# Starting credits on the residual and output-store semaphores of layer 0 and on the output-store and state-transpose semaphores of layer 1, with the waits on them renumbered

A Trainium2 kernel in raw Bass, reviewed for correctness before it was run.

## The reference

~~~python
import numpy as np
import jax
import jax.numpy as jnp
def _softmax(x, axis=-1):
    return jax.nn.softmax(x, axis=axis)
def _gelu(x):
    return jax.nn.gelu(x, approximate=True)
def _silu(x):
    return jax.nn.silu(x)
def _sigmoid(x):
    return jax.nn.sigmoid(x)
def _layernorm(x, axis=-1, eps=1e-05):
    m = jnp.mean(x, axis=axis, keepdims=True)
    v = jnp.var(x, axis=axis, keepdims=True)
    return (x - m) / jnp.sqrt(v + eps)
def _scatter_add(tgt, idx, src, axis=0):
    return tgt.at[idx].add(src)
def _segment_sum(src, seg, n):
    return jax.ops.segment_sum(src, seg, n)
kernel_name = 'mk_recurrent_d2_jaxref_r8_737e60'
def setup_inputs(seed: int=0):
    np.random.seed(seed)
    _w = jnp.asarray
    def _L0_attn_setup():
        import jax, jax.numpy as jnp
        import numpy as np
        from jax import lax
        B, S, H = (8, 512, 128)
        key = jax.random.key(seed)
        ks = jax.random.split(key, 9)
        x = jax.random.normal(ks[0], (B, S, H), dtype=jnp.float32)
        time_decay = jax.random.normal(ks[1], (H,), dtype=jnp.float32) * 0.01
        time_mix_k = jnp.ones((H,), dtype=jnp.float32) * 0.5
        time_mix_v = jnp.ones((H,), dtype=jnp.float32) * 0.5
        time_mix_r = jnp.ones((H,), dtype=jnp.float32) * 0.5
        sc = 1.0 / np.sqrt(H)
        Wk = jax.random.uniform(ks[2], (H, H), jnp.float32, -sc, sc)
        Wv = jax.random.uniform(ks[3], (H, H), jnp.float32, -sc, sc)
        Wr = jax.random.uniform(ks[4], (H, H), jnp.float32, -sc, sc)
        Wo = jax.random.uniform(ks[5], (H, H), jnp.float32, -sc, sc)
        return {'x': x, 'time_decay': time_decay, 'time_mix_k': time_mix_k, 'time_mix_v': time_mix_v, 'time_mix_r': time_mix_r, 'Wk': Wk, 'Wv': Wv, 'Wr': Wr, 'Wo': Wo}
    _L0_attn_in = _L0_attn_setup()
    def _L0_ffn_setup():
        import jax, jax.numpy as jnp
        import numpy as np
        D, H, O, E, TOPK = (128, 512, 128, 8, 2)
        B, S = (4, 128)
        key = jax.random.key(seed)
        ks = jax.random.split(key, 12)
        std = 0.02
        return {'hidden_states': jax.random.normal(ks[0], (B, S, D), dtype=jnp.float32), 'norm_weight': jnp.ones((D,), dtype=jnp.float32), 'router_w': jax.random.normal(ks[1], (E, D), dtype=jnp.float32) * std, 'sw1': jax.random.normal(ks[2], (D, H), dtype=jnp.float32) * (1.0 / np.sqrt(D)), 'sb1': jnp.zeros((H,), dtype=jnp.float32), 'sw2': jax.random.normal(ks[3], (H, O), dtype=jnp.float32) * (1.0 / np.sqrt(H)), 'sb2': jnp.zeros((O,), dtype=jnp.float32), 'ew1': jax.random.normal(ks[4], (E, D, H), dtype=jnp.float32) * (1.0 / np.sqrt(D)), 'eb1': jnp.zeros((E, H), dtype=jnp.float32), 'ew2': jax.random.normal(ks[5], (E, H, O), dtype=jnp.float32) * (1.0 / np.sqrt(H)), 'eb2': jnp.zeros((E, O), dtype=jnp.float32)}
    _L0_ffn_in = _L0_ffn_setup()
    def _L1_attn_setup():
        import jax, jax.numpy as jnp
        import numpy as np
        import math
        D_MODEL, D_STATE, N_HEADS, DT_RANK = (128, 16, 16, 64)
        D_HEAD = D_MODEL // N_HEADS
        B, L = (2, 256)
        def _mhssm(x, A_log, Wx, Wdt, bdt, Wout, bout):
            b, l, d = x.shape
            xh = x.reshape(b, l, N_HEADS, D_HEAD)
            xp = jnp.einsum('blhd,ed->blhe', xh, Wx)
            dt_x = xp[..., :DT_RANK]
            B_x = xp[..., DT_RANK:DT_RANK + D_STATE]
            C_x = xp[..., DT_RANK + D_STATE:]
            dt = jax.nn.softplus(jnp.einsum('blhr,dr->blhd', dt_x, Wdt) + bdt)
            A = -jnp.exp(A_log)
            def step(h, inp):
                dt_t, B_t, C_t, x_t = inp
                A_bar = jnp.exp(dt_t[..., None] * A[None, :, None, :])
                h = A_bar * h + (dt_t * x_t)[..., None] * B_t[:, :, None, :]
                y_t = jnp.einsum('bhdn,bhn->bhd', h, C_t)
                return (h, y_t)
            h0 = jnp.zeros((b, N_HEADS, D_HEAD, D_STATE), dtype=x.dtype)
            inps = (jnp.moveaxis(dt, 1, 0), jnp.moveaxis(B_x, 1, 0), jnp.moveaxis(C_x, 1, 0), jnp.moveaxis(xh, 1, 0))
            _, ys = jax.lax.scan(step, h0, inps)
            y = jnp.moveaxis(ys, 0, 1).reshape(b, l, d)
            return y @ Wout.T + bout
        key = jax.random.key(seed)
        ks = jax.random.split(key, 6)
        x = jax.random.normal(ks[0], (B, L, D_MODEL), dtype=jnp.float32)
        A_log = jnp.broadcast_to(jnp.log(jnp.arange(1, D_STATE + 1, dtype=jnp.float32))[None, :], (N_HEADS, D_STATE))
        s = 1.0 / math.sqrt(D_HEAD)
        Wx = jax.random.uniform(ks[1], (DT_RANK + 2 * D_STATE, D_HEAD), minval=-s, maxval=s, dtype=jnp.float32)
        s2 = 1.0 / math.sqrt(DT_RANK)
        Wdt = jax.random.uniform(ks[2], (D_HEAD, DT_RANK), minval=-s2, maxval=s2, dtype=jnp.float32)
        dt = jnp.exp(jax.random.uniform(ks[3], (D_HEAD,)) * (math.log(0.1) - math.log(0.001)) + math.log(0.001))
        bdt = dt + jnp.log(-jnp.expm1(-dt))
        s3 = 1.0 / math.sqrt(D_MODEL)
        Wout = jax.random.uniform(ks[4], (D_MODEL, D_MODEL), minval=-s3, maxval=s3, dtype=jnp.float32)
        bout = jax.random.uniform(ks[5], (D_MODEL,), minval=-s3, maxval=s3, dtype=jnp.float32)
        return {'x': x, 'A_log': A_log, 'Wx': Wx, 'Wdt': Wdt, 'bdt': bdt, 'Wout': Wout, 'bout': bout}
    _L1_attn_in = _L1_attn_setup()
    def _L1_ffn_setup():
        import jax, jax.numpy as jnp
        import numpy as np
        TOP_K = 2
        TEMP = 0.9
        EPS = 1e-05
        B, S, D, F, E = (2, 256, 128, 512, 8)
        def _moe_forward(x, gate_w, gate_b, w1, b1, w2, b2, ln_g, ln_b):
            logits = (x @ gate_w + gate_b) / TEMP
            topk_vals, topk_idx = jax.lax.top_k(logits, TOP_K)
            keep = jax.nn.one_hot(topk_idx, E, dtype=jnp.bool_).any(-2)
            masked = jnp.where(keep, logits, -jnp.inf)
            gate_probs = jax.nn.softmax(masked, axis=-1)
            h = jnp.einsum('bsd,edf->bsef', x, w1) + b1
            h = jax.nn.gelu(h, approximate=False)
            expert_out = jnp.einsum('bsef,efd->bsed', h, w2) + b2
            out = jnp.einsum('bse,bsed->bsd', gate_probs, expert_out)
            mu = out.mean(-1, keepdims=True)
            var = out.var(-1, keepdims=True)
            out = (out - mu) / jnp.sqrt(var + EPS) * ln_g + ln_b
            return out
        key = jax.random.key(seed)
        ks = jax.random.split(key, 4)
        scale_in = 1.0 / np.sqrt(D)
        scale_ff = 1.0 / np.sqrt(F)
        return {'x': jax.random.normal(ks[0], (B, S, D), jnp.float32), 'gate_w': jax.random.normal(ks[1], (D, E), jnp.float32) * scale_in, 'gate_b': jnp.zeros((E,), jnp.float32), 'w1': jax.random.normal(ks[2], (E, D, F), jnp.float32) * scale_in, 'b1': jnp.zeros((E, F), jnp.float32), 'w2': jax.random.normal(ks[3], (E, F, D), jnp.float32) * scale_ff, 'b2': jnp.zeros((E, D), jnp.float32), 'ln_g': jnp.ones((D,), jnp.float32), 'ln_b': jnp.zeros((D,), jnp.float32)}
    _L1_ffn_in = _L1_ffn_setup()
    _d = {'L0_attn_x': _L0_attn_in['x'], 'L0_attn_time_decay': _L0_attn_in['time_decay'], 'L0_attn_time_mix_k': _L0_attn_in['time_mix_k'], 'L0_attn_time_mix_v': _L0_attn_in['time_mix_v'], 'L0_attn_time_mix_r': _L0_attn_in['time_mix_r'], 'L0_attn_Wk': _L0_attn_in['Wk'], 'L0_attn_Wv': _L0_attn_in['Wv'], 'L0_attn_Wr': _L0_attn_in['Wr'], 'L0_attn_Wo': _L0_attn_in['Wo'], 'L0_ffn_norm_weight': _L0_ffn_in['norm_weight'], 'L0_ffn_router_w': _L0_ffn_in['router_w'], 'L0_ffn_sw1': _L0_ffn_in['sw1'], 'L0_ffn_sb1': _L0_ffn_in['sb1'], 'L0_ffn_sw2': _L0_ffn_in['sw2'], 'L0_ffn_sb2': _L0_ffn_in['sb2'], 'L0_ffn_ew1': _L0_ffn_in['ew1'], 'L0_ffn_eb1': _L0_ffn_in['eb1'], 'L0_ffn_ew2': _L0_ffn_in['ew2'], 'L0_ffn_eb2': _L0_ffn_in['eb2'], 'L1_attn_A_log': _L1_attn_in['A_log'], 'L1_attn_Wx': _L1_attn_in['Wx'], 'L1_attn_Wdt': _L1_attn_in['Wdt'], 'L1_attn_bdt': _L1_attn_in['bdt'], 'L1_attn_Wout': _L1_attn_in['Wout'], 'L1_attn_bout': _L1_attn_in['bout'], 'L1_ffn_gate_w': _L1_ffn_in['gate_w'], 'L1_ffn_gate_b': _L1_ffn_in['gate_b'], 'L1_ffn_w1': _L1_ffn_in['w1'], 'L1_ffn_b1': _L1_ffn_in['b1'], 'L1_ffn_w2': _L1_ffn_in['w2'], 'L1_ffn_b2': _L1_ffn_in['b2'], 'L1_ffn_ln_g': _L1_ffn_in['ln_g'], 'L1_ffn_ln_b': _L1_ffn_in['ln_b']}
    _x0 = _d['L0_attn_x']
    _d['L0_attn_x'] = jax.random.normal(jax.random.fold_in(jax.random.key(seed), 1), (8, 512, 128), dtype=_x0.dtype)
    del _x0
    return _d
def reference(L0_attn_x, L0_attn_time_decay, L0_attn_time_mix_k, L0_attn_time_mix_v, L0_attn_time_mix_r, L0_attn_Wk, L0_attn_Wv, L0_attn_Wr, L0_attn_Wo, L0_ffn_norm_weight, L0_ffn_router_w, L0_ffn_sw1, L0_ffn_sb1, L0_ffn_sw2, L0_ffn_sb2, L0_ffn_ew1, L0_ffn_eb1, L0_ffn_ew2, L0_ffn_eb2, L1_attn_A_log, L1_attn_Wx, L1_attn_Wdt, L1_attn_bdt, L1_attn_Wout, L1_attn_bout, L1_ffn_gate_w, L1_ffn_gate_b, L1_ffn_w1, L1_ffn_b1, L1_ffn_w2, L1_ffn_b2, L1_ffn_ln_g, L1_ffn_ln_b):
    def _L0_attn_ref(x, time_decay, time_mix_k, time_mix_v, time_mix_r, Wk, Wv, Wr, Wo):
        import jax, jax.numpy as jnp
        import numpy as np
        from jax import lax
        B, S, H = (8, 512, 128)
        d = jnp.exp(-jnp.exp(time_decay))
        b, s, h = x.shape
        def step(state, xt):
            new_state = xt + state * d
            return (new_state, state)
        init = jnp.zeros((b, h), dtype=x.dtype)
        _, prev = lax.scan(step, init, jnp.swapaxes(x, 0, 1))
        prev = jnp.swapaxes(prev, 0, 1)
        k_in = x * time_mix_k + prev * (1.0 - time_mix_k)
        v_in = x * time_mix_v + prev * (1.0 - time_mix_v)
        r_in = x * time_mix_r + prev * (1.0 - time_mix_r)
        _k = jnp.einsum('bsh,oh->bso', k_in, Wk)
        v = jnp.einsum('bsh,oh->bso', v_in, Wv)
        r = jax.nn.sigmoid(jnp.einsum('bsh,oh->bso', r_in, Wr))
        out = r * jnp.einsum('bsh,oh->bso', v, Wo)
        return out
    def _L0_ffn_ref(hidden_states, norm_weight, router_w, sw1, sb1, sw2, sb2, ew1, eb1, ew2, eb2):
        import jax, jax.numpy as jnp
        import numpy as np
        D, H, O, E, TOPK = (128, 512, 128, 8, 2)
        B, S = (4, 128)
        b, s, d = hidden_states.shape
        var = jnp.mean(jnp.square(hidden_states), axis=-1, keepdims=True)
        normed = hidden_states * jax.lax.rsqrt(var + 1e-08) * norm_weight
        shared = jnp.maximum(normed @ sw1 + sb1, 0.0) @ sw2 + sb2
        flat = normed.reshape(-1, d)
        T = flat.shape[0]
        probs = jax.nn.sigmoid(flat @ router_w.T)
        scores, idx = jax.lax.top_k(probs, TOPK)
        w = scores / (jnp.sum(scores, axis=-1, keepdims=True) + 1e-06)
        comb = jnp.zeros((T, E), dtype=flat.dtype)
        comb = comb.at[jnp.arange(T)[:, None], idx].add(w)
        h = jnp.maximum(jnp.einsum('td,edh->teh', flat, ew1) + eb1[None, :, :], 0.0)
        eo = jnp.einsum('teh,eho->teo', h, ew2) + eb2[None, :, :]
        routed = jnp.einsum('teo,te->to', eo, comb)
        return shared + routed.reshape(b, s, -1)
    def _L1_attn_ref(x, A_log, Wx, Wdt, bdt, Wout, bout):
        import jax, jax.numpy as jnp
        import numpy as np
        import math
        D_MODEL, D_STATE, N_HEADS, DT_RANK = (128, 16, 16, 64)
        D_HEAD = D_MODEL // N_HEADS
        B, L = (2, 256)
        def _mhssm(x, A_log, Wx, Wdt, bdt, Wout, bout):
            b, l, d = x.shape
            xh = x.reshape(b, l, N_HEADS, D_HEAD)
            xp = jnp.einsum('blhd,ed->blhe', xh, Wx)
            dt_x = xp[..., :DT_RANK]
            B_x = xp[..., DT_RANK:DT_RANK + D_STATE]
            C_x = xp[..., DT_RANK + D_STATE:]
            dt = jax.nn.softplus(jnp.einsum('blhr,dr->blhd', dt_x, Wdt) + bdt)
            A = -jnp.exp(A_log)
            def step(h, inp):
                dt_t, B_t, C_t, x_t = inp
                A_bar = jnp.exp(dt_t[..., None] * A[None, :, None, :])
                h = A_bar * h + (dt_t * x_t)[..., None] * B_t[:, :, None, :]
                y_t = jnp.einsum('bhdn,bhn->bhd', h, C_t)
                return (h, y_t)
            h0 = jnp.zeros((b, N_HEADS, D_HEAD, D_STATE), dtype=x.dtype)
            inps = (jnp.moveaxis(dt, 1, 0), jnp.moveaxis(B_x, 1, 0), jnp.moveaxis(C_x, 1, 0), jnp.moveaxis(xh, 1, 0))
            _, ys = jax.lax.scan(step, h0, inps)
            y = jnp.moveaxis(ys, 0, 1).reshape(b, l, d)
            return y @ Wout.T + bout
        return _mhssm(x, A_log, Wx, Wdt, bdt, Wout, bout)
    def _L1_ffn_ref(x, gate_w, gate_b, w1, b1, w2, b2, ln_g, ln_b):
        import jax, jax.numpy as jnp
        import numpy as np
        TOP_K = 2
        TEMP = 0.9
        EPS = 1e-05
        B, S, D, F, E = (2, 256, 128, 512, 8)
        def _moe_forward(x, gate_w, gate_b, w1, b1, w2, b2, ln_g, ln_b):
            logits = (x @ gate_w + gate_b) / TEMP
            topk_vals, topk_idx = jax.lax.top_k(logits, TOP_K)
            keep = jax.nn.one_hot(topk_idx, E, dtype=jnp.bool_).any(-2)
            masked = jnp.where(keep, logits, -jnp.inf)
            gate_probs = jax.nn.softmax(masked, axis=-1)
            h = jnp.einsum('bsd,edf->bsef', x, w1) + b1
            h = jax.nn.gelu(h, approximate=False)
            expert_out = jnp.einsum('bsef,efd->bsed', h, w2) + b2
            out = jnp.einsum('bse,bsed->bsd', gate_probs, expert_out)
            mu = out.mean(-1, keepdims=True)
            var = out.var(-1, keepdims=True)
            out = (out - mu) / jnp.sqrt(var + EPS) * ln_g + ln_b
            return out
        return _moe_forward(x, gate_w, gate_b, w1, b1, w2, b2, ln_g, ln_b)
    x = L0_attn_x
    xn = _layernorm(x, axis=-1)
    s = _L0_attn_ref(xn, L0_attn_time_decay, L0_attn_time_mix_k, L0_attn_time_mix_v, L0_attn_time_mix_r, L0_attn_Wk, L0_attn_Wv, L0_attn_Wr, L0_attn_Wo)
    g = _silu(_L0_ffn_ref(xn, L0_ffn_norm_weight, L0_ffn_router_w, L0_ffn_sw1, L0_ffn_sb1, L0_ffn_sw2, L0_ffn_sb2, L0_ffn_ew1, L0_ffn_eb1, L0_ffn_ew2, L0_ffn_eb2))
    x = x + s * g
    xn = _layernorm(x, axis=-1)
    s = _L1_attn_ref(xn, L1_attn_A_log, L1_attn_Wx, L1_attn_Wdt, L1_attn_bdt, L1_attn_Wout, L1_attn_bout)
    g = _silu(_L1_ffn_ref(xn, L1_ffn_gate_w, L1_ffn_gate_b, L1_ffn_w1, L1_ffn_b1, L1_ffn_w2, L1_ffn_b2, L1_ffn_ln_g, L1_ffn_ln_b))
    x = x + s * g
    return x
_drawn_inputs = setup_inputs
def setup_inputs(seed=0):
    import zlib
    import numpy as np
    out = dict(_drawn_inputs(seed))
    spreads = {'L0_attn_time_mix_k': (0.5, 0.2),
     'L0_attn_time_mix_v': (0.5, 0.6),
     'L0_attn_time_mix_r': (0.5, 0.6),
     'L0_ffn_norm_weight': (1.0, 0.6),
     'L0_ffn_sb1': (0.0, 0.8),
     'L0_ffn_sb2': (0.0, 0.8),
     'L0_ffn_eb1': (0.0, 0.8),
     'L0_ffn_eb2': (0.0, 0.8),
     'L1_ffn_gate_b': (0.0, 0.532),
     'L1_ffn_b1': (0.0, 0.8),
     'L1_ffn_b2': (0.0, 0.717),
     'L1_ffn_ln_g': (1.0, 0.6),
     'L1_ffn_ln_b': (0.0, 0.8)}
    factors = {'L0_attn_time_decay': 24.532, 'L0_attn_Wr': 4.02, 'L1_attn_Wdt': 3.644}
    for name, (base, spread) in spreads.items():
        noise = np.random.default_rng([zlib.crc32(name.encode()), seed]).standard_normal(out[name].shape)
        drawn = base * np.exp(spread * noise) if base else spread * noise
        out[name] = jnp.asarray(drawn.astype(out[name].dtype))
    for name, factor in factors.items():
        out[name] = (out[name] * factor).astype(out[name].dtype)
    return out
~~~

## The kernel before

This version passed the check below.

Parts that the change does not touch are left out, as marked.

~~~python
def run_layer0(nc, ctx, shared, dram):
    from concourse import mybir
    F32, F32R, U32 = mybir.dt.float32, mybir.dt.float32r, mybir.dt.uint32
    ALU, ACT, AX = mybir.AluOpType, mybir.ActivationFunctionType, mybir.AxisListType
    def sb(name, shape, dt=F32):
        return ctx.enter_context(nc.sbuf_tensor("l0_" + name, shape, dt))
    def sem(name):
        return ctx.enter_context(nc.semaphore("l0_" + name))
    P = 128
    B, S = dram["x"].shape[:2]
    J = S // P
    EXPERTS = 8
    E = EXPERTS + 1
    C = 4
    N = E * C
    RING = 2 * C
    LO_ON_POOL = (1,)
    LN_EPS, RMS_EPS, SUM_EPS = 1e-5, 1e-8, 1e-6
    w1h, w1l, w2h, w2l = (shared[k] for k in ("w1h", "w1l", "w2h", "w2l"))
    hh, hl = shared["hh"], shared["hl"]
    t, acc = shared["t"], shared["acc"]
    ident, iota8 = shared["ident"], shared["iota8"]
    PH, PY, G = shared["PH"], shared["PY"], shared["G"]
    CB1, CB2 = 0, E * C
    CTD, CMV, CMR, CNW = CB2 + E, CB2 + E + 1, CB2 + E + 2, CB2 + E + 3
# ... lines 26 to 77 left out
    z_made, tz_made, prod_made = sem("z_made"), sem("tz_made"), sem("prod_made")
    prodT_done, xo_made, xo_out = sem("prodT_done"), sem("xo_made"), sem("xo_out")
    dve_passed, sp_passed = sem("dve_passed"), sem("sp_passed")
    NP = len(LO_ON_POOL)
    ND = C - NP
    PREP, TAIL = 17, 1
# ... lines 84 to 97 left out
    def apart(eng, passed):
        eng.sem_inc(passed, 1)
    def rolled(eng, body):
        body(0, 0, True, False)
        with eng.Fori(0, (B - 2) // 2) as k:
            body(2 * k + 1, 1, False, False)
            body(2 * k + 2, 0, False, False)
        body(B - 1, 1, False, True)
    block = ctx.enter_context(nc.Block())
    @block.sync
    def _(sp):
        def load_x(b, first):
            if not first:
                sp.wait_ge(xn_made, b)
                apart(sp, sp_passed)
            sp.dma_start(xin[:, :, :], x_tok[b]).then_inc(xin_in, 16)
        def load_gate(b, e, first):
            s = e % len(gate)
            if e >= len(gate):
                sp.wait_ge(t_made, b * EXPERTS + e - len(gate) + 1)
            elif not first:
                sp.wait_ge(t_made, (b - 1) * EXPERTS + e + EXPERTS - len(gate) + 1)
            apart(sp, sp_passed)
            sp.dma_start(gate[s][:, :], dram["comb0"][b, e].partition_broadcast(P)).then_inc(gate_in[s], 16)
        def store_comb(b):
            sp.wait_ge(combT_made, b + 1)
            apart(sp, sp_passed)
            sp.dma_start(dram["comb0"][b], combT[:, :]).then_inc(comb_out, 16)
        def tail_dma(b):
            sp.wait_ge(xo_made, b)
            apart(sp, sp_passed)
            sp.dma_start(xres[:, :, :], x_tok[b]).then_inc(xres_in, 16)
        def store_x1(b):
            sp.wait_ge(xo_made, b + 1)
            apart(sp, sp_passed)
            sp.dma_start(x1_tok[b], xo[:, :, :]).then_inc(xo_out, 16)
        load_x(0, True)
        sp.dma_start(cols[:, :], dram["cols0"]).then_inc(cols_in, 16)
        sp.dma_start(rw[:, :], dram["rw"]).then_inc(cols_in, 16)
        sp.dma_start(ident[:, :], dram["ident"]).then_inc(cols_in, 16)
        sp.dma_start(iota8[:, :], dram["iota8"]).then_inc(cols_in, 16)
        sp.dma_start(wa[:, 0:3, :], dram["wa"].rearrange("k p n -> p k n")).then_inc(wa_in, 16)
        for e in range(E):
            s = e % 3
            if e >= 3:
                sp.wait_ge(hi_made, e - 2)
                sp.wait_ge(lo_made, e - 2)
            w1 = dram["ew1"][e] if e < EXPERTS else dram["sw1"]
            w2 = dram["ew2"][e] if e < EXPERTS else dram["sw2"]
            sp.dma_start(stage[s][:, 0:C * P], w1).then_inc(stage_in[s], 16)
            sp.dma_start(stage[s][:, C * P:].rearrange("p (c n) -> p c n", c=C),
                         w2.rearrange("(c p) n -> p c n", p=P)).then_inc(stage_in[s], 16)
        store_comb(0)
        def body(b, par, first, last):
            sp.wait_ge(comb_out, 16 * (b + 1))
            apart(sp, sp_passed)
            for e in range(len(gate)):
                load_gate(b, e, first)
            if not last:
                load_x(b + 1, False)
            if not first:
                tail_dma(b - 1)
            for e in range(len(gate), EXPERTS):
                load_gate(b, e, first)
                if e == len(gate) and not first:
                    store_x1(b - 1)
            if not last:
                store_comb(b + 1)
        rolled(sp, body)
        tail_dma(B - 1)
        store_x1(B - 1)
        sp.wait_ge(xo_out, 16 * B)
    @block.tensor
    def _(pe):
        def three_pass(out, wh, wl, h, l, start=True, stop=True):
            pe.matmul(out, wh, h, start=start, stop=False)
            pe.matmul(out, wl, h, start=False, stop=False)
            return pe.matmul(out, wh, l, start=False, stop=stop)
        def up(b, par, e, first):
            if e == 0:
                pe.wait_ge(nl_made, b + 1)
            if first:
                pe.wait_ge(hi_made, e + 1)
                pe.wait_ge(lo_made, e + 1)
            for c in range(C):
                if not (first and e == 0):
                    pe.wait_ge(hid_made, b * N + (e - 1) * C + c + 1)
                w = slice(c * P, (c + 1) * P)
                three_pass(PH[c][:, :], first_weights(e)[0][:, w], first_weights(e)[1][:, w], nh[par][:, :], nl[par][:, :]).then_inc(up_done, 1)
        def down(b, par, e, first):
            if not (first and e == 0):
                pe.wait_ge(t_made, b * EXPERTS + min(e, EXPERTS))
                if e == 0:
                    pe.wait_ge(z_made, b)
            for c in range(C):
                if c in LO_ON_POOL:
                    pe.wait_ge(lo_pool, b * E * NP + e * NP + LO_ON_POOL.index(c) + 1)
                else:
                    own = [k for k in range(C) if k not in LO_ON_POOL]
# ... lines 197 to 204 left out
            return last
        def transpose_x(b, first):
            pe.wait_ge(xn_made, b + 1)
            if not first:
                pe.wait_ge(rv_made, b)
            transposes(G[0], xn)
            transposes(G[1], xr).then_inc(xposed, 1)
        def logits(b, first):
            pe.wait_ge(nT_made, b + 1)
            if not first:
                pe.wait_ge(combT_made, b)
            for j in range(J):
                last = pe.matmul(G[2][:, j * EXPERTS:(j + 1) * EXPERTS], nT[:, j * P:(j + 1) * P], rw[:, :],
                                 start=True, stop=True)
            last.then_inc(logits_done, 1)
        def transpose_comb(b):
            pe.wait_ge(comb_made, b + 1)
            for j in range(J):
                last = pe.transpose(G[2][0:EXPERTS, j * P:(j + 1) * P], comb[:, j, :], ident[:, :])
            last.then_inc(combT_done, 1)
        def attention(b):
            pe.wait_ge(mixed_lo, b + 1)
            pe.wait_ge(nT_made, b + 1)
            three_pass(G[0][:, :], woh[:, :], wol[:, :], vh[:, :], vl[:, :])
            three_pass(G[1][:, :], wrh[:, :], wrl[:, :], rh[:, :], rl[:, :]).then_inc(attn_done, 1)
        def transpose_prod(b):
            pe.wait_ge(prod_made, b + 1)
            pe.wait_ge(xo_made, b)
            for j in range(J):
                last = pe.transpose(G[2][:, j * P:(j + 1) * P], prod[:, j * P:(j + 1) * P], ident[:, :])
            last.then_inc(prodT_done, 1)
        pe.wait_ge(wa_in, 16)
        pe.matmul(G[2][:, 0:P], wa[:, 0, :], wa[:, 1, :], start=True, stop=True).then_inc(wvo_done, 1)
        pe.wait_ge(cols_in, 16 * 4)
        transpose_x(0, True)
        pe.wait_ge(attn_w, 1)
        logits(0, True)
        transpose_comb(0)
        attention(0)
        def body(b, par, first, last):
            for e in range(E):
                up(b, par, e, first)
                if e == 2 and not first:
                    pe.wait_ge(combT_made, b + 1)
                    transpose_prod(b - 1)
                if e == 3 and not last:
                    transpose_x(b + 1, False)
                if e == 5 and not last:
                    if not first:
                        pe.wait_ge(xo_made, b)
                    logits(b + 1, False)
                if e == 7 and not last:
                    transpose_comb(b + 1)
                if e == E - 1 and not last:
                    attention(b + 1)
                if e > 0:
                    down(b, par, e - 1, first)
            down(b, par, E - 1, first)
        rolled(pe, body)
        transpose_prod(B - 1)
    @block.scalar
    def _(act):
        def hidden(b, par, e, first):
            for c in range(C):
                act.wait_ge(up_done, b * N + e * C + c + 1)
                if not (first and e < 2):
                    act.wait_ge(y_done, b * E + e - 1)
                if not (first and e == 0):
                    if c in LO_ON_POOL:
                        act.wait_ge(lo_pool, b * E * NP + (e - 1) * NP + LO_ON_POOL.index(c) + 1)
                    else:
                        own = [k for k in range(C) if k not in LO_ON_POOL]
                        act.wait_ge(lo_dve, b * E * ND + (e - 1) * ND + own.index(c) + 1)
                bias = cols[:, CB1 + e * C + c:CB1 + e * C + c + 1]
                act.activation(hh[slot_of(par, e, c)][:, :], PH[c][:, :], ACT.Relu, bias=bias)
                act.activation(hid[c][:, :], PH[c][:, :], ACT.Relu, bias=bias).then_inc(hid_made, 1)
        def evacuate_x(b, par, first):
# ... lines 282 to 382 left out
    def _(dve):
# ... lines 384 to 463 left out
            for k in range(2):
                dve.tensor_tensor(eq[:, :, k, :], iota8[:, :].rearrange("p (j e) -> p j e", j=J),
                                  idxf[:, :, k:k + 1].to_broadcast([P, J, EXPERTS]), ALU.is_equal)
            chain(b, 12, dve.tensor_scalar(ex[:, :, :], ex[:, :, :], 1.0, None, ALU.add))
            dve.tensor_tensor(sel[:, :, :], eq[:, :, 0, :], eq[:, :, 1, :], ALU.add)
            chain(b, 13, dve.reciprocal(prob[:, :, :], ex[:, :, :]))
            chain(b, 14, dve.tensor_tensor(sel[:, :, :], sel[:, :, :], prob[:, :, :], ALU.mult))
            chain(b, 15, dve.tensor_reduce(tot[:, 0, :], sel[:, :, :], AX.X, ALU.add))
            chain(b, 16, dve.tensor_scalar(tot[:, 0, :], tot[:, 0, :], SUM_EPS, None, ALU.add))
            chain(b, 17, dve.reciprocal(tot[:, 1, :], tot[:, 0, :]))
            dve.tensor_tensor(comb[:, :, :], sel[:, :, :], tot[:, 1:2, :].rearrange("p k j -> p j k").to_broadcast([P, J, EXPERTS]),
                              ALU.mult).then_inc(comb_made, 1)
        def keep_comb(b, first):
            dve.wait_ge(combT_done, b + 1)
            if not first:
                dve.wait_ge(comb_out, 16 * b)
            dve.tensor_copy(combT[:, :], G[2][0:EXPERTS, :]).then_inc(combT_made, 1)
        def gated(b, par):
            dve.wait_ge(tr_made, b + 1)
            dve.scalar_tensor_tensor(rv[par][:, :], tr[:, :], 1.0, G[0][:, :], ALU.add, ALU.mult).then_inc(rv_made, 1)
        def product(b, par):
            dve.wait_ge(tz_made, b + 1)
            tchain(b, 1, dve.scalar_tensor_tensor(q[:, :], tz[:, :], 1.0, z[:, :], ALU.add, ALU.mult))
            dve.scalar_tensor_tensor(prod[:, :], q[:, :], 0.25, rv[par][:, :], ALU.mult, ALU.mult).then_inc(prod_made, 1)
        def add_residual(b):
            dve.wait_ge(prodT_done, b + 1)
            dve.wait_ge(xres_in, 16 * (b + 1))
            dve.wait_ge(xo_out, 16 * b)
            dve.tensor_tensor(xo[:, :, :].rearrange("p j d -> p (j d)"), G[2][:, :],
                              xres[:, :, :].rearrange("p j d -> p (j d)"), ALU.add).then_inc(xo_made, 1)
        dve.wait_ge(zero_made, 2)
        dve.wait_ge(cols_in, 16 * 4)
        normalise(0, True)
        rms(0)
        dve.wait_ge(set_step, 1)
        dve.tensor_tensor(wol[:, :], wa[:, 3, :], woh[:, :].bitcast(F32), ALU.subtract)
        dve.tensor_tensor(wrl[:, :], wa[:, 2, :], wrh[:, :].bitcast(F32), ALU.subtract).then_inc(attn_w, 1)
        dve.wait_ge(decay_made, 1)
        split_normed(0, 0)
        mix(0)
        route_keys(0)
        route(0)
        keep_comb(0, True)
        split_mixed(0)
        gated(0, 0)
        def body(b, par, first, last):
            for e in range(E):
                low_part(b, par, e, first)
                if e > 0:
                    weigh(b, e - 1, first)
                if e == 0 and not last:
                    normalise(b + 1, False)
                if e == 1:
                    if not first:
                        product(b - 1, 1 - par)
                if e == 2 and not last:
                    rms(b + 1)
                if e == 3 and not first:
# ... lines 522 to 538 left out
def run_layer1(nc, ctx, shared, dram):
    from concourse import mybir
    F32, F32R, U32 = mybir.dt.float32, mybir.dt.float32r, mybir.dt.uint32
    ALU, ACT, AX = mybir.AluOpType, mybir.ActivationFunctionType, mybir.AxisListType
    def sb(name, shape, dt=F32):
        return ctx.enter_context(nc.sbuf_tensor("l1_" + name, shape, dt))
    def sem(name):
        return ctx.enter_context(nc.semaphore("l1_" + name))
    P = 128
    B, S = dram["x"].shape[:2]
    J = S // P
    E = 8
    C = 4
    N = E * C
    RING = 2 * C
    HID = 2
    BANKS = 3
    NS = 16
    PER = NS // E
    HALF = 8
    RX = 3
    R = dram["wxr"].shape[0]
    LO_ON_POOL = (0, 2, 3)
    LN_EPS, TEMP = 1e-5, 0.9
# ... lines 563 to 566 left out
    PH, PY, G = shared["PH"][0:3], shared["PY"], shared["G"][0:2]
    PB, PC = shared["PH"][3], shared["G"][2]
    CB1, CB2 = 0, E * C
    CBDT, CBOUT, CA = CB2 + E, CB2 + E + 1, CB2 + E + 2
# ... lines 571 to 631 left out
    y2_done, t_made, acc_made = sem("expert_done"), sem("t_made"), sem("acc_made")
    accT_done, s1T_done, z_made, tz_made = sem("accT_done"), sem("s1T_done"), sem("z_made"), sem("tz_made")
    xo_made, xo_out = sem("xo_made"), sem("xo_out")
    dve_passed, sp_passed = sem("dve_passed"), sem("sp_passed")
    NP = len(LO_ON_POOL)
    ND = C - NP
    PREP, TAIL = 9, 6
    OWN = [c for c in range(C) if c not in LO_ON_POOL]
# ... lines 640 to 654 left out
    def apart(eng, passed):
        eng.sem_inc(passed, 1)
    def rolled(eng, body):
        body(0, 0, True, False)
        with eng.Fori(0, (B - 2) // 2) as k:
            body(2 * k + 1, 1, False, False)
            body(2 * k + 2, 0, False, False)
        body(B - 1, 1, False, True)
    block = ctx.enter_context(nc.Block())
    @block.sync
    def _(sp):
        def load_x(b, first):
            if not first:
                sp.wait_ge(xposed, b)
                apart(sp, sp_passed)
            sp.dma_start(xn[:, :, :], x1_tok[b]).then_inc(xin_in, 16)
        def load_gate(b, e, first):
            s = e % len(gate)
            if e >= len(gate) or not first:
                sp.wait_ge(t_made, b * E + e - len(gate) + 1)
            apart(sp, sp_passed)
            sp.dma_start(gate[s][:, :], dram["comb1"][b, e].partition_broadcast(P)).then_inc(gate_in[s], 16)
        def store_comb(b):
            sp.wait_ge(combT_made, b + 1)
            apart(sp, sp_passed)
            sp.dma_start(dram["comb1"][b], combT).then_inc(comb_out, 16)
        def load_residual(b):
            sp.wait_ge(xo_out, 16 * b)
            apart(sp, sp_passed)
            sp.dma_start(xres[:, :, :], x1_tok[b]).then_inc(xres_in, 16)
        def store_out(b):
            sp.wait_ge(xo_made, b + 1)
            apart(sp, sp_passed)
            sp.dma_start(out_tok[b], xres[:, :, :]).then_inc(xo_out, 16)
        load_x(0, True)
        for dst, name in ((cols[:, :], "cols1"), (gb[:, :, :].rearrange("p j e -> p (j e)"), "gb"), (lng[:, :], "lng"),
                          (lnb[:, :], "lnb"), (gw[:, :], "gw")):
            sp.dma_start(dst, dram[name]).then_inc(cols_in, 16)
        sp.dma_start(wtmp[:, 0, :], dram["mask"]).then_inc(w_in, 16)
        sp.dma_start(wtmp[:, 1, :], dram["wout"]).then_inc(w_in, 16)
        sp.dma_start(wset[:, :, :], dram["ws"].rearrange("k p n -> p k n")).then_inc(w_in, 16)
        sp.dma_start(wx64[:, 0, :], dram["wxr"]).then_inc(w_in, 16)
        sp.dma_start(wx64[:, 1, :], dram["wdt"]).then_inc(w_in, 16)
        sp.dma_start(picks[:, :, :], dram["pick"].rearrange("k p n -> p k n")).then_inc(w_in, 16)
        for e in range(E):
            s = e % 3
            if e >= 3:
                sp.wait_ge(hi_made, e - 2)
                sp.wait_ge(lo_made, e - 2)
            sp.dma_start(stage[s][:, 0:C * P], dram["w1"][e]).then_inc(stage_in[s], 16)
            sp.dma_start(stage[s][:, C * P:].rearrange("p (c n) -> p c n", c=C),
                         dram["w2"][e].rearrange("(c p) n -> p c n", p=P)).then_inc(stage_in[s], 16)
        store_comb(0)
        def body(b, par, first, last):
            sp.wait_ge(comb_out, 16 * (b + 1))
            apart(sp, sp_passed)
            for e in range(E):
                load_gate(b, e, first)
                if e == 1:
                    if not last:
                        load_x(b + 1, False)
                    if not first:
                        load_residual(b - 1)
                if e == 4 and not first:
                    store_out(b - 1)
            if not last:
                store_comb(b + 1)
        rolled(sp, body)
        load_residual(B - 1)
        store_out(B - 1)
        sp.wait_ge(xo_out, 16 * B)
    @block.tensor
    def _(pe):
        def three_pass(out, wh, wl, h, l, start=True, stop=True):
            pe.matmul(out, wh, h, start=start, stop=False)
            pe.matmul(out, wl, h, start=False, stop=False)
            return pe.matmul(out, wh, l, start=False, stop=stop)
        def up(b, par, e, c, first):
            k = e * C + c
            if k == 0:
                pe.wait_ge(nl_made, b + 1)
            if first and c == 0:
                pe.wait_ge(hi_made, e + 1)
                pe.wait_ge(lo_made, e + 1)
            if k >= BANKS:
                pe.wait_ge(hid_made, b * N + k - BANKS + 1)
            elif not first:
                before = max(n for n in range(N) if n % BANKS == k)
                pe.wait_ge(hid_made, (b - 1) * N + before + 1)
            w = slice(c * P, (c + 1) * P)
            three_pass(PH[k % BANKS][:, :], w1h[:, e, w], w1l[:, e, w], nh[par][:, :], nl[par][:, :]).then_inc(up_done, 1)
        def down(b, e, first):
            if not (first and e == 0):
                pe.wait_ge(t_made, b * E + e)
            for c in range(C):
                lo_ready(pe, b, e, c)
                s = slot_of(e, c)
                last = three_pass(PY[:, :], w2h[:, e * C + c, :], w2l[:, e * C + c, :], hh[s][:, :], hl[s][:, :],
# ... lines 753 to 784 left out
            pe.wait_ge(xn_made, b + 1)
            if not first:
                pe.wait_ge(z_made, b - 1)
            transposes(G[1], xn[:, :, :].rearrange("p j d -> p (j d)"), xposed)
        def logits(b, first):
            pe.wait_ge(nT_made, b + 1)
            if not first:
                pe.wait_ge(xo_made, b - 1)
            for j in range(J):
                last = pe.matmul(G[0][:, j * E:(j + 1) * E], xT[:, j * P:(j + 1) * P], gw[:, :], start=True, stop=True)
            last.then_inc(logits_done, 1)
        def transpose_comb(b):
            pe.wait_ge(comb_made, b + 1)
            pe.wait_ge(set_hi, 4 * (b + 1))
            for j in range(J):
                last = pe.transpose(G[0][0:E, j * P:(j + 1) * P], comb[:, j, :], ident[:, :])
            last.then_inc(combT_done, 1)
        def project(b):
            pe.wait_ge(yl_made, b + 1)
            pe.wait_ge(combT_made, b + 1)
            three_pass(G[0][:, :], woh[:, :], wol[:, :], yh[:, :], yl[:, :]).then_inc(wout_done, 1)
        def transpose_acc(b):
            pe.wait_ge(acc_made, (b + 1) * (E - 1))
            transposes(G[1], acc, accT_done)
        def transpose_s1(b):
            pe.wait_ge(s1_made, b + 1)
            transposes(G[0], s1, s1T_done)
        pe.wait_ge(w_in, 16 * 6)
        pe.matmul(G[0][:, 0:P], wx64[:, 0, :], wx64[:, 1, :], start=True, stop=True).then_inc(wt_done, 1)
        pe.wait_ge(cols_in, 16 * 5)
        transpose_x(0, True)
        pe.wait_ge(small_lo, 1)
        logits(0, True)
        step_sizes(0, 0)
        compact(0, 0, True)
        transpose_comb(0)
        def body(b, par, first, last):
            for e in range(E):
                for c in range(C):
                    up(b, par, e, c, first)
                    n = e * PER + c // 2
                    (spread_b, spread_c)[c % 2](b, n)
                if e == 0 and not first:
                    pe.wait_ge(combT_made, b + 1)
                    project(b - 1)
                if e == 1 and not first:
                    pe.wait_ge(set_hi, 4 * (b + 1))
                    transpose_acc(b - 1)
                if e == 2 and not first:
                    transpose_s1(b - 1)
                if e == 3 and not last:
                    if first:
                        pe.wait_ge(set_hi, 4 * (b + 1))
                    else:
                        pe.wait_ge(z_made, b)
                    transpose_x(b + 1, False)
                if e == 5 and not last:
                    if not first:
                        pe.wait_ge(xo_made, b)
                    else:
                        pe.wait_ge(combT_made, b + 1)
# ... lines 846 to 860 left out
    def _(act):
# ... lines 862 to 864 left out
                act.wait_ge(up_done, b * N + k + 1)
                if not (first and e < 2):
                    act.wait_ge(y2_done, b * E + e - 1)
                if k >= HID:
                    lo_ready(act, b, (k - HID) // C, (k - HID) % C)
                elif not first:
                    lo_ready(act, b - 1, E - 1, C - HID + k)
                bias = cols[:, CB1 + k:CB1 + k + 1]
                act.activation(hh[slot_of(e, c)][:, :], PH[k % BANKS][:, :], ACT.Gelu, bias=bias)
                act.activation(hid[c % HID][:, :], PH[k % BANKS][:, :], ACT.Gelu, bias=bias).then_inc(hid_made, 1)
        def evacuate_x(b, par, first):
            act.wait_ge(xposed, b + 1)
            if not first:
                act.wait_ge(u_made, b)
                act.wait_ge(logits_done, b)
            act.activation(xT[:, :], G[1][:, :], ACT.Identity)
            act.activation(nh[par][:, :], G[1][:, :], ACT.Identity).then_inc(nT_made, 1)
        def gate_tanh(b):
            act.wait_ge(gap_made, b + 1)
            act.activation(th[:, :, 0:1], gap[:, :, :], ACT.Tanh, scale=0.5 / TEMP).then_inc(th_made, 1)
        def window(b, first):
            act.wait_ge(v_made, b + 1)
            act.activation(soft[:, :], soft[:, :], ACT.Exp).then_inc(e_made, 1)
            for s, bank in enumerate((PB, PC)):
                evacuate_set(b, s, bank, first)
            act.wait_ge(e1_made, b + 1)
            if not first:
                act.wait_ge(s1T_done, b - 1)
            act.activation(s1[:, :], u[:, :], ACT.Ln).then_inc(ln_made, 1)
            evacuate_set(b, 2, G[0], first)
            act.wait_ge(dt_made, b + 1)
            if first:
                act.wait_ge(lo_made, E)
            for n in range(NS):
                if not first:
                    act.wait_ge(scan_made, (b - 1) * NS + n + 1)
                act.activation(abar[:, n, :], dt[:, :], ACT.Exp, scale=aneg[:, n:n + 1]).then_inc(abar_made, 1)
                if n == 3:
                    evacuate_set(b, 3, G[1], first)
        def evacuate_set(b, s, bank, first):
            act.wait_ge(set_done, 4 * b + s + 1)
            if not first and s % 2 == 0:
                act.wait_ge(c_done, b * NS)
            if s > 0 or not first:
                act.wait_ge(set_lo, 4 * b + s)
            act.activation(bch[:, s, :], bank[:, :], ACT.Identity)
            act.activation(tz[:, :, :].rearrange("p j d -> p (j d)"), bank[:, :], ACT.Identity).then_inc(set_hi, 1)
        def split_y(b, first):
            act.wait_ge(y_made, (b + 1) * (NS - 1))
            if not first:
                act.wait_ge(wout_done, b)
            act.activation(yh[:, :], y[:, :], ACT.Identity).then_inc(yh_made, 1)
        def evacuate_s1(b, first):
            act.wait_ge(wout_done, b + 1)
            if not first:
                act.wait_ge(s1T_done, b)
            act.activation(s1[:, :], G[0][:, :], ACT.Identity, bias=cols[:, CBOUT:CBOUT + 1]).then_inc(s1_made, 1)
        def tanh_z(b):
            act.wait_ge(z_made, b + 1)
            act.activation(tz[:, :, :], z[:, :, :], ACT.Tanh, scale=0.5).then_inc(tz_made, 1)
        act.wait_ge(cols_in, 16 * 5)
        act.activation(aneg[:, :], cols[:, CA:CA + NS], ACT.Exp).then_inc(a_made, 1)
        act.wait_ge(small_made, 1)
        act.activation(wth[:, :], wtmp[:, 2, :], ACT.Identity)
        act.activation(woh[:, :], wtmp[:, 1, :], ACT.Identity)
        act.activation(wsh[:, :, :], wset[:, :, :], ACT.Identity)
        act.activation(pick[:, :, :], picks[:, :, :], ACT.Identity).then_inc(small_hi, 1)
        evacuate_x(0, 0, True)
        for e in range(E):
            act.wait_ge(stage_in[e % 3], 32 * (e // 3 + 1))
            act.activation(w1h[:, e, :], stage[e % 3][:, 0:C * P], ACT.Identity)
            act.activation(w2h[:, e * C:(e + 1) * C, :], stage[e % 3][:, C * P:].rearrange("p (c n) -> p c n", c=C),
                           ACT.Identity).then_inc(hi_made, 1)
        gate_tanh(0)
        window(0, True)
        def body(b, par, first, last):
            for e in range(E):
                hidden(b, e, first)
                if e == 0 and not first:
                    evacuate_s1(b - 1, False)
                if e == 2 and not first:
                    tanh_z(b - 1)
                if e == 3 and not last:
# ... lines 948 to 1001 left out
    def _(dve):
# ... lines 1003 to 1119 left out
            dve.tensor_tensor(u[:, :], dt[:, :], xT[:, :], ALU.mult).then_inc(u_made, 1)
            split_set(b, 2)
            split_set(b, 3)
        def split_y(b):
            dve.wait_ge(yh_made, b + 1)
            dve.tensor_tensor(yl[:, :], y[:, :], yh[:, :].bitcast(F32), ALU.subtract).then_inc(yl_made, 1)
        def norm_experts(b):
            dve.wait_ge(accT_done, b + 1)
            for j in range(J):
                i = dve.bn_stats(st2[:, j, :], G[1][:, j * P:(j + 1) * P])
            tchain(b, 1, i)
            apart(dve, dve_passed)
            for j in range(J):
                i = dve.bn_aggr(mv2[:, j, :], st2[:, j, :])
            tchain(b, 2, i)
            dve.tensor_scalar(var[:, 1, :], mv2[:, :, 1], LN_EPS, None, ALU.add).then_inc(tvar_made, 1)
        def norm_experts2(b):
            dve.wait_ge(trstd_made, b + 1)
            for j in range(J):
                i = dve.tensor_scalar(z[:, j, :], G[1][:, j * P:(j + 1) * P], mv2[:, j, 0:1], rstd[:, 1, j:j + 1],
                                      ALU.subtract, ALU.mult)
            tchain(b, 3, i)
            tchain(b, 4, dve.tensor_tensor(z[:, :, :], z[:, :, :], lng[:, None, :].to_broadcast([P, J, P]), ALU.mult))
            dve.tensor_tensor(z[:, :, :], z[:, :, :], lnb[:, None, :].to_broadcast([P, J, P]), ALU.add).then_inc(z_made, 1)
        def finish(b):
            dve.wait_ge(tz_made, b + 1)
            tchain(b, 5, dve.scalar_tensor_tensor(z[:, :, :], tz[:, :, :], 1.0, z[:, :, :], ALU.add, ALU.mult))
            dve.wait_ge(s1T_done, b + 1)
            tchain(b, 6, dve.scalar_tensor_tensor(z[:, :, :], z[:, :, :], 0.5,
                                                  G[0][:, :].rearrange("p (j d) -> p j d", j=J), ALU.mult, ALU.mult))
            dve.wait_ge(xres_in, 16 * (b + 1))
            dve.tensor_tensor(xres[:, :, :], xres[:, :, :], z[:, :, :], ALU.add).then_inc(xo_made, 1)
        dve.wait_ge(cols_in, 16 * 5)
        dve.wait_ge(half_made, 1)
        normalise(0)
        normalise2(0)
        dve.wait_ge(a_made, 1)
        dve.tensor_scalar(aneg[:, :], aneg[:, :], -1.0, None, ALU.mult)
        dve.wait_ge(w_in, 16 * 6)
        dve.wait_ge(wt_done, 1)
        dve.tensor_tensor(wtmp[:, 2, :], G[0][:, 0:P], wtmp[:, 0, :], ALU.mult)
        dve.tensor_tensor(wset[:, :, :], wset[:, :, :], wtmp[:, 0:1, :].to_broadcast([P, 4, P]),
                          ALU.mult).then_inc(small_made, 1)
        dve.wait_ge(small_hi, 1)
        dve.tensor_tensor(wtl[:, :], wtmp[:, 2, :], wth[:, :].bitcast(F32), ALU.subtract)
        dve.tensor_tensor(wol[:, :], wtmp[:, 1, :], woh[:, :].bitcast(F32), ALU.subtract)
        dve.tensor_tensor(wsl[:, :, :], wset[:, :, :], wsh[:, :, :].bitcast(F32), ALU.subtract).then_inc(small_lo, 1)
        split_normed(0, 0)
        route(0)
        step_in(0, True)
        softmax_of_two(0)
        softplus(0, True)
        keep_comb(0, True)
        def body(b, par, first, last):
            for e in range(E):
# ... lines 1175 to 1209 left out
def build_program(nc, dram):
# ... lines 1211 to 1213 left out
    P, C = 128, 4
    EXPERTS = dram["ew1"].shape[0]
    S = dram["x"].shape[1]
    with ExitStack() as ctx:
        def sb(name, shape, dt=F32):
            return ctx.enter_context(nc.sbuf_tensor(name, shape, dt))
        def psum(name):
            return ctx.enter_context(nc.psum_tensor(name, [P, 512], F32))
# ... lines 1222 to 1235 left out
def lay_out(i):
    import numpy as np
    P, HEADS = 128, 16
    E = i["L0_ffn_eb1"].shape[0]
    D_HEAD = P // HEADS
    NS, R = i["L1_attn_A_log"].shape[1], i["L1_attn_Wdt"].shape[1]
# ... lines 1242 to 1247 left out
    place = np.tile(np.arange(D_HEAD), HEADS)
    same_head = head[:, None] == head[None, :]
    out = {
# ... lines 1251 to 1257 left out
        "iota8": np.tile(np.arange(E, dtype=np.float32), (P, 4)),
        "wa": np.stack([np.asarray(i["L0_attn_Wv"]), np.asarray(i["L0_attn_Wo"]).T, np.asarray(i["L0_attn_Wr"]).T]),
        "ew1": i["L0_ffn_ew1"], "ew2": i["L0_ffn_ew2"], "sw1": i["L0_ffn_sw1"], "sw2": i["L0_ffn_sw2"],
        "cols1": np.concatenate([chunks(i["L1_ffn_b1"]), chunks(i["L1_ffn_b2"]),
                                 np.tile(np.asarray(i["L1_attn_bdt"]), HEADS)[:, None], columns(i["L1_attn_bout"]),
                                 np.repeat(np.asarray(i["L1_attn_A_log"]), D_HEAD, axis=0)], axis=1),
        "gb": np.tile(np.asarray(i["L1_ffn_gate_b"]), (P, 4)),
        "lng": np.tile(np.asarray(i["L1_ffn_ln_g"]), (P, 1)),
        "lnb": np.tile(np.asarray(i["L1_ffn_ln_b"]), (P, 1)),
# ... lines 1267 to 1269 left out
        "ws": np.stack([np.tile(wx[R + k * D_HEAD:R + (k + 1) * D_HEAD].T, (HEADS, HEADS))
                        for k in range(2 * NS // D_HEAD)]),
        "wxr": np.tile(wx[:R], (1, HEADS)),
        "wdt": np.tile(np.asarray(i["L1_attn_Wdt"]).T, (1, HEADS)),
# ... lines 1274 to 1277 left out
def kernel(**inputs):
# ... lines 1279 to 1283 left out
    dram = {name: nc.dram_tensor("in_" + name, a.shape, mybir.dt.from_np(a.dtype), kind="ExternalInput").ap()
            for name, a in arrays.items()}
    B, S, D = arrays["x"].shape
    E = arrays["ew1"].shape[0]
    f32 = mybir.dt.float32
    dram["x1"] = nc.dram_tensor("x1", (B, S, D), f32, kind="Internal").ap()
    dram["comb0"] = nc.dram_tensor("comb0", (B, E, S), f32, kind="Internal").ap()
    dram["comb1"] = nc.dram_tensor("comb1", (B, E, S), f32, kind="Internal").ap()
    dram["out"] = nc.dram_tensor("out", (B, S, D), f32, kind="ExternalOutput").ap()
# ... lines 1293 to 1296 left out
~~~

## The change

Four counters, `xo_made` and `xo_out` in layer 0 and `xo_out` and `s1T_done` in layer 1, get one unit of credit at the start of the engine that owns them. The credit stands for "the buffer is free before the first batch". Every wait on these counters moves up by one unit (1, or 16 where DMAs count), so the first batch waits for a real value instead of zero. The order of the work and the arithmetic stay as they were.

~~~diff
--- before.py
+++ after.py
@@ -123,15 +123,16 @@
             sp.wait_ge(combT_made, b + 1)
             apart(sp, sp_passed)
             sp.dma_start(dram["comb0"][b], combT[:, :]).then_inc(comb_out, 16)
         def tail_dma(b):
-            sp.wait_ge(xo_made, b)
+            sp.wait_ge(xo_made, b + 1)
             apart(sp, sp_passed)
             sp.dma_start(xres[:, :, :], x_tok[b]).then_inc(xres_in, 16)
         def store_x1(b):
-            sp.wait_ge(xo_made, b + 1)
+            sp.wait_ge(xo_made, b + 2)
             apart(sp, sp_passed)
             sp.dma_start(x1_tok[b], xo[:, :, :]).then_inc(xo_out, 16)
+        sp.sem_inc(xo_out, 16)
         load_x(0, True)
         sp.dma_start(cols[:, :], dram["cols0"]).then_inc(cols_in, 16)
         sp.dma_start(rw[:, :], dram["rw"]).then_inc(cols_in, 16)
         sp.dma_start(ident[:, :], dram["ident"]).then_inc(cols_in, 16)
@@ -165,9 +166,9 @@
                 store_comb(b + 1)
         rolled(sp, body)
         tail_dma(B - 1)
         store_x1(B - 1)
-        sp.wait_ge(xo_out, 16 * B)
+        sp.wait_ge(xo_out, 16 * (B + 1))
     @block.tensor
     def _(pe):
         def three_pass(out, wh, wl, h, l, start=True, stop=True):
             pe.matmul(out, wh, h, start=start, stop=False)
@@ -228,9 +229,9 @@
             three_pass(G[0][:, :], woh[:, :], wol[:, :], vh[:, :], vl[:, :])
             three_pass(G[1][:, :], wrh[:, :], wrl[:, :], rh[:, :], rl[:, :]).then_inc(attn_done, 1)
         def transpose_prod(b):
             pe.wait_ge(prod_made, b + 1)
-            pe.wait_ge(xo_made, b)
+            pe.wait_ge(xo_made, b + 1)
             for j in range(J):
                 last = pe.transpose(G[2][:, j * P:(j + 1) * P], prod[:, j * P:(j + 1) * P], ident[:, :])
             last.then_inc(prodT_done, 1)
         pe.wait_ge(wa_in, 16)
@@ -250,9 +251,9 @@
                 if e == 3 and not last:
                     transpose_x(b + 1, False)
                 if e == 5 and not last:
                     if not first:
-                        pe.wait_ge(xo_made, b)
+                        pe.wait_ge(xo_made, b + 1)
                     logits(b + 1, False)
                 if e == 7 and not last:
                     transpose_comb(b + 1)
                 if e == E - 1 and not last:
@@ -487,11 +488,12 @@
             dve.scalar_tensor_tensor(prod[:, :], q[:, :], 0.25, rv[par][:, :], ALU.mult, ALU.mult).then_inc(prod_made, 1)
         def add_residual(b):
             dve.wait_ge(prodT_done, b + 1)
             dve.wait_ge(xres_in, 16 * (b + 1))
-            dve.wait_ge(xo_out, 16 * b)
+            dve.wait_ge(xo_out, 16 * (b + 1))
             dve.tensor_tensor(xo[:, :, :].rearrange("p j d -> p (j d)"), G[2][:, :],
                               xres[:, :, :].rearrange("p j d -> p (j d)"), ALU.add).then_inc(xo_made, 1)
+        dve.sem_inc(xo_made, 1)
         dve.wait_ge(zero_made, 2)
         dve.wait_ge(cols_in, 16 * 4)
         normalise(0, True)
         rms(0)
@@ -678,15 +680,16 @@
             sp.wait_ge(combT_made, b + 1)
             apart(sp, sp_passed)
             sp.dma_start(dram["comb1"][b], combT).then_inc(comb_out, 16)
         def load_residual(b):
-            sp.wait_ge(xo_out, 16 * b)
+            sp.wait_ge(xo_out, 16 * (b + 1))
             apart(sp, sp_passed)
             sp.dma_start(xres[:, :, :], x1_tok[b]).then_inc(xres_in, 16)
         def store_out(b):
             sp.wait_ge(xo_made, b + 1)
             apart(sp, sp_passed)
             sp.dma_start(out_tok[b], xres[:, :, :]).then_inc(xo_out, 16)
+        sp.sem_inc(xo_out, 16)
         load_x(0, True)
         for dst, name in ((cols[:, :], "cols1"), (gb[:, :, :].rearrange("p j e -> p (j e)"), "gb"), (lng[:, :], "lng"),
                           (lnb[:, :], "lnb"), (gw[:, :], "gw")):
             sp.dma_start(dst, dram[name]).then_inc(cols_in, 16)
@@ -721,9 +724,9 @@
                 store_comb(b + 1)
         rolled(sp, body)
         load_residual(B - 1)
         store_out(B - 1)
-        sp.wait_ge(xo_out, 16 * B)
+        sp.wait_ge(xo_out, 16 * (B + 1))
     @block.tensor
     def _(pe):
         def three_pass(out, wh, wl, h, l, start=True, stop=True):
             pe.matmul(out, wh, h, start=start, stop=False)
@@ -808,8 +811,9 @@
             transposes(G[1], acc, accT_done)
         def transpose_s1(b):
             pe.wait_ge(s1_made, b + 1)
             transposes(G[0], s1, s1T_done)
+        pe.sem_inc(s1T_done, 1)
         pe.wait_ge(w_in, 16 * 6)
         pe.matmul(G[0][:, 0:P], wx64[:, 0, :], wx64[:, 1, :], start=True, stop=True).then_inc(wt_done, 1)
         pe.wait_ge(cols_in, 16 * 5)
         transpose_x(0, True)
@@ -888,9 +892,9 @@
             for s, bank in enumerate((PB, PC)):
                 evacuate_set(b, s, bank, first)
             act.wait_ge(e1_made, b + 1)
             if not first:
-                act.wait_ge(s1T_done, b - 1)
+                act.wait_ge(s1T_done, b)
             act.activation(s1[:, :], u[:, :], ACT.Ln).then_inc(ln_made, 1)
             evacuate_set(b, 2, G[0], first)
             act.wait_ge(dt_made, b + 1)
             if first:
@@ -916,9 +920,9 @@
             act.activation(yh[:, :], y[:, :], ACT.Identity).then_inc(yh_made, 1)
         def evacuate_s1(b, first):
             act.wait_ge(wout_done, b + 1)
             if not first:
-                act.wait_ge(s1T_done, b)
+                act.wait_ge(s1T_done, b + 1)
             act.activation(s1[:, :], G[0][:, :], ACT.Identity, bias=cols[:, CBOUT:CBOUT + 1]).then_inc(s1_made, 1)
         def tanh_z(b):
             act.wait_ge(z_made, b + 1)
             act.activation(tz[:, :, :], z[:, :, :], ACT.Tanh, scale=0.5).then_inc(tz_made, 1)
@@ -1143,9 +1147,9 @@
             dve.tensor_tensor(z[:, :, :], z[:, :, :], lnb[:, None, :].to_broadcast([P, J, P]), ALU.add).then_inc(z_made, 1)
         def finish(b):
             dve.wait_ge(tz_made, b + 1)
             tchain(b, 5, dve.scalar_tensor_tensor(z[:, :, :], tz[:, :, :], 1.0, z[:, :, :], ALU.add, ALU.mult))
-            dve.wait_ge(s1T_done, b + 1)
+            dve.wait_ge(s1T_done, b + 2)
             tchain(b, 6, dve.scalar_tensor_tensor(z[:, :, :], z[:, :, :], 0.5,
                                                   G[0][:, :].rearrange("p (j d) -> p j d", j=J), ALU.mult, ALU.mult))
             dve.wait_ge(xres_in, 16 * (b + 1))
             dve.tensor_tensor(xres[:, :, :], xres[:, :, :], z[:, :, :], ALU.add).then_inc(xo_made, 1)
~~~

## The check

The check is the build for the chip, then a run in the instruction-level simulator with its race detector on. The run must end, and the outputs must be finite and agree with the reference within bounds. The ways it can end:

A. it passes
B. a data race: two accesses to the same memory (SBUF, PSUM or DRAM) that nothing orders, a PSUM bank conflict among them
C. a semaphore race: a wait that different increments can meet, or an increment or clear that is not ordered with a wait and can change what the wait sees
D. deadlock or hang: instructions wait on each other for ever, whether the build finds the cycle, the simulator stops, or the run times out
E. NaN or inf turns up in an output or on the way
F. wrong values: finite, but they differ from the reference by more than the check allows
G. a read of memory that was never written or still holds another tile's data, or an access out of bounds
H. the build refuses the kernel: no space, an operand or instruction that the hardware rules do not allow, or a check of the builder such as low-precision accumulation
I. the chip stops the program with an error

## The review, before the run

The change moves no data instruction. The risk is a wait left at its old number, a credit on the wrong counter, or two sources of increments that a wait cannot tell apart.

**Layer 0 `xo_made`.** The increments are `dve.sem_inc(xo_made, 1)`, then one per `add_residual(b)`. After `add_residual(b)` the value is b+2.
- `tail_dma(b)` waits for b+1, so `add_residual(b-1)` is done and `xres` is free. For b=0 the credit meets it.
- `store_x1(b)` waits for b+2, which is `add_residual(b)` itself. At b=7 this is 9, and the total is 1+8=9.
- `transpose_prod(b)` waits for b+1, so `add_residual(b-1)` has read `G[2]`.
- `logits(b + 1, False)` in body b waits for b+1, so `add_residual(b-1)` has read `G[2]`. At b=1 the value is 2, which the credit alone cannot meet.

The next increment cannot overtake the first waits. `add_residual(0)` waits for `prodT_done` and `xres_in`, both of which follow the waits for 1 on PE and SP.

**Layer 0 `xo_out`.** SP adds 16, then each `store_x1(b)` adds 16.
- `add_residual(b)` waits for 16(b+1), so `store_x1(b-1)` has landed before `xo` is overwritten.
- `store_x1(0)` is issued only after `xo_made` reaches 2, hence after DVE passed its wait for 16. Partial completions of that DMA therefore cannot satisfy that wait.
- The same chain leaves at most one store in flight at every later step.
- The final wait is 16·9=144, and the total is 16+128=144.

**Layer 1 `xo_out`.** `load_residual(b)` waits for 16(b+1), so `store_out(b-1)` has finished reading `xres`. The credit, the waits and the DMA issues are all on SP, so program order covers them. The final wait is again 144.

Layer 1 `xo_made` receives no credit. Its waits in `store_out` (b+1), `logits` (b-1) and the PE body (b) are correctly unchanged. The names carry different prefixes (`l0_`, `l1_`), so the layers' counters are separate objects.

**Layer 1 `s1T_done`.** `pe.sem_inc(s1T_done, 1)` comes first, then one increment per `transpose_s1(b)`, giving b+2 after it.
- `window(b)` waits for b, so `transpose_s1(b-2)` is done. `window(1)` needs only the credit.
- `evacuate_s1(b)` waits for b+1, so `transpose_s1(b-1)` has read `s1`.
- `finish(b)` waits for b+2, so the current transpose is in `G[0]`. Had this stayed at b+1, DVE could have read `G[0]` too soon; it was moved.
- `transpose_s1(0)` needs `s1_made` from `evacuate_s1(0)`, which follows that function's own wait for 1. The credit and the transpose are not confused.

**Deadlock.** Each credit precedes every wait in its own engine's stream and depends on nothing. No cycle is added, and all final totals meet the last waits exactly.

**Loops.** The waits inside `Fori` remain affine in `k`. `store_x1(b - 1)` at b=2k+1 waits for 2k+2 where it was 2k+1.

**Builder and race detector.** `sem_inc` already runs on SP and DVE through `apart`. PE and the amount 16 are new among the shown lines.

The place of least trust is `sp.sem_inc(xo_out, 16)`. The Trainium skill's DMA page advises a dedicated DMA semaphore that is 0 at its first DMA use, with waits at multiples of 16. The multiples hold; the other two conditions do not. The logic only needs the count, and the credit is ordered before the first DMA by SP's program order.

A second small doubt is whether the counters of layer 1 stand at zero before PE's immediate increment. SP already counted at the start of layer 1 through `load_x(0, True)`.

**Memory and numerics.** Shapes, dtypes, tile lifetimes and matmul flags are unchanged. Every reuse of `xres`, `xo`, `s1`, `G[0]` and `G[2]` keeps its old edge. Hidden waits on these counters cannot be excluded, but the visible set covers every reuse these counters have to guard.

Chances: A 86%, B 3%, C 4%, D 3%, E 0.5%, F 1%, G 0.5%, H 1.5%, I 0.5%.

Forecast: A

## The result

The version passed the check.

## Which parts matter

Each of these was run through the same check:

- the change without its part at lines 127 to 134 (from `sp.wait_ge(xo_made, b)`) of the kernel before: read memory that it had not written, or went out of bounds ("RuntimeError: Attempt to read data for sbuf tensor l0_xo (id: 57) accessed memory that's uninitialized")
- the change without its part at lines 254 to 494 (from `pe.wait_ge(xo_made, b)`) of the kernel before: deadlocked ("DeadlockException: Deadlock detected! / simulate(): machine quiescent with 14 timeline(s) still parked — deadlock: /   core 0 I-181: parked on SemWait { wait: SyncWait { sync_type: semaphore, id: 151, ant_name: Some("l0_xo_made"), wait_mode: sem_ge_reg, wait_value: None, wait_reg: Some("SP_tmp_139") }, receive_overhead_ns: 0 }")
- the change without its part at lines 892 to 1147 (from `act.wait_ge(s1T_done, b - 1)`) of the kernel before: failed with a data race ("PsumBankConflict: PSUM bank conflict (core 0): DVE READ(G0) and the earlier PE WRITE(G0) both use PSUM bank 5, partitions 0-31, and nothing orders them: the earlier instruction is PE instruction #4290 and engine DVE is only synchronized with PE instructions through #4286. Two engines may not access one 2048-byte PSUM bank within the same 32-partition quadrant at the same time, reads included and whether or not their bytes overlap (here partitions 0-127 on PE and 0-127 on DVE): the bank is one single-ported RAM per partition and the hardware does not arbi")

## Why

It holds because each counter's credit and all of its shown waits moved together. The runs with a part left out show what happens when they move apart.

**Layer 0 `xo_made`, credit kept, SP waits old.** `add_residual(b)` leaves the counter at b+2, and `store_x1(b)` now has `sp.wait_ge(xo_made, b + 2)`. With lines 127 to 134 left out, `store_x1(0)` waits for 1, which `dve.sem_inc(xo_made, 1)` meets alone. That run failed on reading uninitialised `l0_xo`. The part also holds `sp.sem_inc(xo_out, 16)`. Without it, `add_residual(0)`, the first shown writer of `xo`, waits for 16, which only that store could supply, so the store was bound to come first.

**Layer 0 `xo_made`, waits raised, credit gone.** Lines 254 to 494 hold DVE's credit, the `logits` wait and the `xo_out` wait in `add_residual`. In code order:
- SP reaches `tail_dma(0)` in body 1, ahead of `store_x1(0)`.
- PE reaches `transpose_prod(0)` in body 1 at `e == 2`.
- The increment both need would come from `add_residual(0)` on DVE.

SP and PE both ask for 1 at these places. `add_residual(0)` first waits for `prodT_done`, which PE holds, and `xres_in`, which SP holds. Neither can arrive. The run deadlocked with a wait on `l0_xo_made` parked. Its register, `SP_tmp_139`, fits an SP wait inside the rolled loop, where body 1 lies.

In the full version the credit is ahead of every shown DVE wait of layer 0. The increment of `add_residual(0)` cannot be mistaken for it, since that increment follows the first waits on SP and PE.

**Layer 1 `s1T_done`.** `pe.sem_inc(s1T_done, 1)` comes first, so `transpose_s1(b)` brings the counter to b+2, and `finish(b)` has `dve.wait_ge(s1T_done, b + 2)`. With lines 892 to 1147 left out, all three consumers kept their old numbers. `finish(0)` would pass on the credit alone. The detector reported a DVE read of `G0` that nothing ordered after a PE write of `G0`. The only DVE wait in that part is the one in `finish`, just before its read of `G[0]`.

**`xo_out` in both layers.** Sixteen units are added by SP itself, before its first DMA. In layer 0, `store_x1(b)` is issued only after `xo_made` reaches b+2, so DVE has already passed its wait for 16(b+1). A store's partial completions cannot meet that wait. In layer 1 the credit, the waits and the DMA issues are all on SP. Both layers end at 16+8·16=144, and both last waits ask for 16·9=144.

**What the evidence does not settle.** The parts were left out in groups, so no run isolates one wait. The two ACT waits on `s1T_done` were never reverted on their own. Reverting either last `xo_out` wait, layer 1's `load_residual` wait or the wait in `transpose_prod` is not shown (not run). Some may be covered by other edges. For instance, for b from 1 to 6, `logits(b + 1, False)` waits for the same count earlier on PE than the next body's `transpose_prod(b)`.

## On a chip

The Trainium skill's DMA page says a DMA semaphore must be 0 at first DMA use; both `xo_out` counters stand at 16 there, since the code issues `sp.sem_inc(xo_out, 16)` before the first store. The simulator accepted this; nothing shown settles whether a chip run would.

## The review in hindsight

The forecast of a pass was right. The deciding step was to write each counter's value after its n-th real increment (b+2 for `xo_made` and `s1T_done`) and compare every shown wait with it. It then asked whether the credit and the first real increment could be confused.

Two of its sentences are matched by runs. "Had this stayed at b+1, DVE could have read `G[0]` too soon" is the bank conflict reported when the `s1T_done` consumers kept their old numbers. Its reading of `store_x1(b)` as waiting for "`add_residual(b)` itself" is the edge whose loss gave the uninitialised read of `l0_xo`.

The deadlock run bears on its point that "`add_residual(0)` waits for `prodT_done` and `xres_in`, both of which follow the waits for 1 on PE and SP". The same chain that keeps the credit unambiguous becomes a cycle when the credit is missing.

Its concern about a DMA semaphore that is not 0 at first use did not trip the check, and it remains open for a chip. No real flaw stands out.

## What to carry to other kernels

When a semaphore gets a starting credit, list every wait on it across all engines and compare each with the value after the n-th real increment. In the runs above a credit with an old wait gave a read of unwritten memory or a PSUM bank conflict, and raised waits without the credit gave a deadlock. Then, to see that the credit and the first real increment cannot be confused, it is enough, as in this kernel, that the first real increment cannot happen until the waits meant for the credit have passed. For a DMA counter the skill's page also asks for zero at first use, so a credit there deserves a separate look before a chip run.
